# A change to a kernel

A Trainium2 kernel in raw Bass. Each change is traced through the code before it is run; then its result is given, and at the end why.

## The inputs

From the reference program:

~~~python
kernel_name = 'mk_xattn_ffn_d1_seqx_r8_46d9ff'
~~~

The reference program's inputs, by name, type and shape:

~~~text
x: float32 [64, 64, 128]
ctx_2048: float32 [64, 64, 256]
mask_BxS2_fk1: float32 [64, 64]
L0_xattn_W_src: float32 [256, 256]
L0_xattn_b_src: float32 [256]
L0_xattn_W_tgt: float32 [128, 128]
L0_xattn_b_tgt: float32 [128]
L0_xattn_W_out: float32 [128, 256]
L0_xattn_b_out: float32 [128]
L0_ffn_w_gate: float32 [352, 128]
L0_ffn_w_up: float32 [352, 128]
L0_ffn_w_down: float32 [128, 352]
~~~

## The kernel

This version passes the check below. Parts that the changes do not touch are left out, as marked.

~~~python
from contextlib import ExitStack
import concourse.bass as bass
from concourse import mybir
F32 = mybir.dt.float32
BF16 = mybir.dt.bfloat16
ALU = mybir.AluOpType
ACT = mybir.ActivationFunctionType
AX = mybir.AxisListType
P = 128
B, S, D = 64, 64, 128
C = 256
I = 352
H, HD = 8, 16
BLK = 16
TILES = 4
GT = TILES * P
NG = B * S // GT
NT = NG * TILES
PAIRS = H // 2
IP = 384
NB_X, NB_H = D // BLK, I // BLK
WP = 88
WR = I // WP
WBLK = 2 * WR * NB_X
WALL = WBLK + IP // BLK
UNITS = NT // 2
LAG = 7
EPS = 1e-5
BIG = 1e30
FLOOR = 1.0 + 2.0 ** -20
MAGIC = 2.0 ** 22
SIXTH_UP = (1.0 + 2.0 ** -22) / 6.0
TINY, TINY_UP = 1e-12, 1e-12 * (1.0 + 2.0 ** -22)
def on(g):
    return 0 <= g < NG
def evacuations():
    place = {}
    for m in range(NT + LAG + 1):
        if m % TILES == 1 and on(m // TILES + 1):
            place["x", m // TILES + 1] = len(place)
        if 0 <= m - LAG < NT:
            place["h", m - LAG] = len(place)
    return place
def xattn_ffn(nc, x, ctxT, mask_pairs, mask_rows, WsT, bkvq, WtT, WoT, bo, wg, wu, wd, out):
    with ExitStack() as ctx:
        def sb(name, shape, dt=F32):
            return ctx.enter_context(nc.sbuf_tensor(name, shape, dt))
        def sem(name):
            return ctx.enter_context(nc.semaphore(name))
# ... lines 50 to 63 left out
        wdT = sb("wdT", [P, 3, D])
        x_all = sb("x_all", [P, NT, D])
# ... lines 66 to 91 left out
        hh = [sb(f"hh{i}", [P, 2 * NB_H, BLK]) for i in range(2)]
        amh = [sb(f"amh{i}", [P, 2 * NB_H]) for i in range(2)]
        uph = sb("uph", [P, 2 * NB_H])
        ivh = [sb(f"ivh{i}", [P, 2 * NB_H]) for i in range(2)]
        sch = [sb(f"sch{i}", [P, 2 * NB_H]) for i in range(4)]
        wq_y, wq_a, wq_u = (sb(n, [P, WALL, BLK]) for n in ("wq_y", "wq_a", "wq_u"))
        yh, rh = ([w[:, i * 2 * NB_H:(i + 1) * 2 * NB_H, :] for i in range(2)] for w in (wq_y, wq_u))
        hq = [sb(f"hq{i}", [P, 2, IP]) for i in range(2)]
        hT = [sb(f"hT{i}", [P, 3, P]) for i in range(2)]
        sg = [mask_bc[:, 2 * GT + i * I:2 * GT + (i + 1) * I] for i in range(2)]
        uh = mask_bc[:, 2 * GT + 2 * I:2 * GT + 4 * I].rearrange("p (t i) -> p t i", t=2)
        y_out = [mask_bc[:, s * GT:(s + 1) * GT].rearrange("p (t d) -> p t d", t=TILES) for s in range(2)]
        wq_am, wq_nsc, wq_up, wq_iv = (sb(n, [P, WALL]) for n in ("wq_am", "wq_nsc", "wq_up", "wq_iv"))
        warm = sb("warm", [P, TILES])
        a_pair = ctx.enter_context(nc.psum_tensor("a_pair", [P, 2, 512], F32))
        bank = {i: ctx.enter_context(nc.psum_tensor(f"bank{i}", [P, 512], F32)) for i in (0, 1, 4, 5, 6, 7)}
        banks = [a_pair[:, i - 2, :] if i in (2, 3) else bank[i] for i in range(8)]
        s_bank, av_bank, o_bank, w0, w1 = banks[0:4], banks[4], banks[5], banks[6], banks[7]
        gu_bank, ah, d_bank, t_bank = (w0, w1, av_bank), a_pair[:, :, 0:I], o_bank, banks[0:2]
        last_av = banks[1]
        ld_x = [sem(f"ld_x{g}") for g in range(NG)]
        ld_c = [sem(f"ld_c{g}") for g in range(NG)]
        ld_m = [sem(f"ld_m{g}") for g in range(NG)]
        ld_ws, ld_wt, ld_b, ld_o, ld_fw, ld_mb = (sem(n) for n in ("ld_ws", "ld_wt", "ld_b", "ld_o", "ld_fw", "ld_mb"))
        out_d = [sem(f"out_d{s}") for s in range(2)]
        c_zero, c_id, c_sel, c_head, c_bk, mb_zero, v_zero, hq_zero, w_zero, nm_ok, bo_pe, bo_ok = (
            sem(n) for n in ("c_zero", "c_id", "c_sel", "c_head", "c_bk", "mb_zero", "v_zero", "hq_zero",
                             "w_zero", "nm_ok", "bo_pe", "bo_ok"))
        w_t, w_sb, wam_ok, wup_ok, wiv_ok, wy_ok, wa_ok, wu_ok, wr_ok, wq_ok = (
            sem(n) for n in ("w_t", "w_sb", "wam_ok", "wup_ok", "wiv_ok", "wy_ok", "wa_ok", "wu_ok", "wr_ok", "wq_ok"))
        stat1, aggr1, var1, nm1_ok, rstd1, nb1_ok, xn_ok, xb_ok = (
            sem(n) for n in ("stat1", "aggr1", "var1", "nm1_ok", "rstd1", "nb1_ok", "xn_ok", "xb_ok"))
        pe_xnT, pe_k, pe_q, pe_v, pe_s, pe_mm, pe_T, pe_av, pe_rd, pe_o = (
            sem(n) for n in ("pe_xnT", "pe_k", "pe_q", "pe_v", "pe_s", "pe_mm", "pe_T", "pe_av", "pe_rd", "pe_o"))
        xnT_ok, k_ok, qm_ok, v_ok, mx_ok, p_ok, sum_ok, rd_ok, rb_ok, pT_ok, av_ok, updT_ok, x2_ok = (
            sem(n) for n in ("xnT_ok", "k_ok", "qm_ok", "v_ok", "mx_ok", "p_ok", "sum_ok", "rd_ok", "rb_ok", "pT_ok",
                             "av_ok", "updT_ok", "x2_ok"))
        stat2, aggr2, var2, nm2_ok, rstd2, xn2_ok, am2_ok, sc2_ok, up2_ok, iv2_ok, y2_ok, a2_ok, u2_ok, r2_ok, xq_ok = (
            sem(n) for n in ("stat2", "aggr2", "var2", "nm2_ok", "rstd2", "xn2_ok", "am2_ok", "sc2_ok", "up2_ok",
                             "iv2_ok", "y2_ok", "a2_ok", "u2_ok", "r2_ok", "xq_ok"))
        pe_x0, x0_ok, pe_t, t_ok, pe_g, pe_u, pe_dn = (
            sem(n) for n in ("pe_x0", "x0_ok", "pe_t", "t_ok", "pe_g", "pe_u", "pe_dn"))
        sg_ok, h_ok, amh_ok, uph_ok, ivh_ok, sch_ok, yh_ok, ah_ok, uh_ok, rh_ok, hq_ok, yo_ok = (
            sem(n) for n in ("sg_ok", "h_ok", "amh_ok", "uph_ok", "ivh_ok", "sch_ok", "yh_ok", "ah_ok",
                             "uh_ok", "rh_ok", "hq_ok", "yo_ok"))
        x_tiles = x.rearrange("(n p) d -> p n d", p=P)
        out_tiles = out.rearrange("(n p) d -> p n d", p=P)
        cT_halves = ctxT.rearrange("(c p) t -> p c t", p=P)
        t_place = evacuations()
        def tiles(g):
            return slice(g * TILES, (g + 1) * TILES)
        def past(eng, semaphore, value):
            if value > 0:
                eng.wait_ge(semaphore, value)
        block = ctx.enter_context(nc.Block())
        @block.sync
        def _(sp):
            def load_x(g):
                sp.dma_start(x_all[:, tiles(g), :], x_tiles[:, tiles(g), :]).then_inc(ld_x[g], 16)
            def load_c(g):
                past(sp, pe_v, g - 3)
                sp.dma_start(cT[g % 4][:, :, :], cT_halves[:, :, g * GT:(g + 1) * GT]).then_inc(ld_c[g], 16)
            def load_m(g):
                t = slice(g * GT, (g + 1) * GT)
                sp.dma_start(mask_bc[:, t], mask_rows[:, t].to_broadcast([P, GT])).then_inc(ld_m[g], 16)
            def store(g):
                sp.wait_ge(yo_ok, g + 1)
                sp.dma_start(out_tiles[:, tiles(g), :], y_out[g % 2][:, :, :]).then_inc(out_d[g % 2], 16)
            load_x(0)
            load_c(0)
            load_x(1)
            load_m(0)
            sp.wait_ge(mb_zero, 1)
            for p in range(PAIRS):
                sp.dma_start(mask_b[32 * p:32 * p + 2, :, :].rearrange("b n s -> b (n s)"), mask_pairs).then_inc(ld_mb, 16)
            sp.wait_ge(w_zero, 2)
            for r, w in ((0, wg), (1, wu)):
                sp.dma_start(w_all[0:WP, r * WBLK // 2:(r + 1) * WBLK // 2, :].rearrange("p (r n) k -> p r (n k)", r=WR),
                             w.rearrange("(r p) k -> p r k", p=WP)).then_inc(ld_fw, 16)
            sp.dma_start(w_all[:, WBLK:WBLK + NB_H, :].rearrange("p n k -> p (n k)"), wd).then_inc(ld_fw, 16)
            load_c(1)
            load_x(2)
            sp.dma_start(woT[:, :, :], WoT.rearrange("(c p) o -> p c o", p=P)).then_inc(ld_o, 16)
            sp.dma_start(b_out[:, 0, :], bo.to_broadcast([P, D])).then_inc(ld_o, 16)
            load_m(1)
            load_x(3)
            load_c(2)
            load_m(2)
            for g in range(3, NG):
                if g + 1 < NG:
                    load_x(g + 1)
                load_m(g)
                load_c(g)
            for g in range(NG):
                store(g)
            for s in range(2):
                sp.wait_ge(out_d[s], 16 * (NG // 2))
        @block.gpsimd
        def _(pool):
            def rstd1_of(g):
                pool.wait_ge(aggr1, g + 1)
                nc.gpsimd.tensor_scalar(ve1[:, tiles(g)], mv1[:, tiles(g), 1], EPS, 1.0, ALU.add, ALU.mult).then_inc(var1, 1)
                nc.gpsimd.tensor_scalar(nm1[:, tiles(g)], mv1[:, tiles(g), 0], -1.0, 0.0, ALU.mult, ALU.add).then_inc(nm1_ok, 1)
                pool.wait_ge(var1, g + 1)
                nc.gpsimd.tensor_tensor(rs1[:, tiles(g)], ve1[:, tiles(g)], minus_half[:, :], ALU.pow).then_inc(rstd1, 1)
                pool.wait_ge(rstd1, g + 1)
                pool.wait_ge(nm1_ok, g + 1)
                nc.gpsimd.tensor_tensor(nb1[:, tiles(g)], nm1[:, tiles(g)], rs1[:, tiles(g)], ALU.mult).then_inc(nb1_ok, 1)
            def rstd2_of(g):
                pool.wait_ge(aggr2, g + 1)
                nc.gpsimd.tensor_scalar(ve2[:, tiles(g)], mv2[:, tiles(g), 1], EPS, 1.0, ALU.add, ALU.mult).then_inc(var2, 1)
                nc.gpsimd.tensor_scalar(nm2[:, tiles(g)], mv2[:, tiles(g), 0], -1.0, 0.0, ALU.mult, ALU.add).then_inc(nm2_ok, 1)
                pool.wait_ge(var2, g + 1)
                nc.gpsimd.tensor_tensor(rs2[:, tiles(g)], ve2[:, tiles(g)], minus_half[:, :], ALU.pow).then_inc(rstd2, 1)
            def xn2_of(g):
                pool.wait_ge(rstd2, g + 1)
                pool.wait_ge(nm2_ok, g + 1)
                pool.wait_ge(x2_ok, g + 1)
                past(pool, am2_ok, g)
                past(pool, y2_ok, g)
                for j in range(TILES):
                    n = g * TILES + j
                    last = nc.gpsimd.tensor_scalar(xn2[:, j * NB_X:(j + 1) * NB_X, :].rearrange("p n k -> p (n k)"),
                                                   x_all[:, n, :], nm2[:, n:n + 1], rs2[:, n:n + 1], ALU.add, ALU.mult)
                last.then_inc(xn2_ok, 1)
            def scales2_of(g):
                pool.wait_ge(am2_ok, g + 1)
                past(pool, iv2_ok, g)
                nc.gpsimd.tensor_scalar(up2[:, :], am2[:, :], SIXTH_UP, TINY_UP, ALU.mult, ALU.max).then_inc(up2_ok, 1)
                past(pool, xq_ok, g)
                nc.gpsimd.tensor_scalar(sc2[:, :], am2[:, :], -1.0 / 6.0, -TINY, ALU.mult, ALU.min).then_inc(sc2_ok, 1)
            def add_bias(g):
                pool.wait_ge(bo_ok, 1)
                pool.wait_ge(xn_ok, g + 1)
                xs = x_all[:, tiles(g), :]
                nc.gpsimd.tensor_tensor(xs, xs, b_out[:, :, :].to_broadcast([P, TILES, D]), ALU.add).then_inc(xb_ok, 1)
            def expand_reciprocals(g):
                pool.wait_ge(rd_ok, g + 1)
                past(pool, pe_rd, g)
                nc.gpsimd.tensor_copy(rden_bc[:, :, :].rearrange("r j (h d) -> r (j h) d", d=HD),
                                      rden[:, :, :, :].rearrange("r j p e -> r (j p e)").unsqueeze(2).to_broadcast(
                                          [P, TILES * H, HD])).then_inc(rb_ok, 1)
            def y_of(g):
                pool.wait_ge(iv2_ok, g + 1)
                past(pool, r2_ok, g)
                nc.gpsimd.tensor_tensor(y2[:, :, :], xn2[:, :, :],
                                        iv2[:, :].unsqueeze(2).to_broadcast([P, TILES * NB_X, BLK]),
                                        ALU.mult).then_inc(y2_ok, 1)
            def xq_of(g):
                pool.wait_ge(r2_ok, g + 1)
                pool.wait_ge(sc2_ok, g + 1)
                nc.gpsimd.tensor_tensor(xq_all[:, tiles(g), :].rearrange("p t (n k) -> p (t n) k", k=BLK),
                                        r2[:, :, :],
                                        sc2[:, :].unsqueeze(2).to_broadcast([P, TILES * NB_X, BLK]),
                                        ALU.mult).then_inc(xq_ok, 1)
            nc.gpsimd.memset(ident[:, :], 0.0).then_inc(c_zero, 1)
            nc.gpsimd.memset(neg_ident[:, :], 0.0).then_inc(c_zero, 1)
# ... lines 249 to 262 left out
            nc.gpsimd.tensor_scalar(neg_mask[:, tiles(0), :], mask_b[:, tiles(0), :], BIG, -BIG,
                                    ALU.mult, ALU.add).then_inc(nm_ok, 1)
            rstd1_of(1)
            nc.gpsimd.tensor_scalar(neg_mask[:, TILES:, :], mask_b[:, TILES:, :], BIG, -BIG,
                                    ALU.mult, ALU.add).then_inc(nm_ok, 1)
            for i in range(2):
                nc.gpsimd.memset(hq[i][:, :, I:IP], 0.0).then_inc(hq_zero, 1)
            rstd1_of(2)
            add_bias(0)
            def attn_step(k):
# ... lines 273 to 282 left out
                if k == 0:
                    pool.wait_ge(wiv_ok, 1)
                    nc.gpsimd.tensor_tensor(wq_y[:, :, :], w_all[:, :, :],
                                            wq_iv[:, :].unsqueeze(2).to_broadcast([P, WALL, BLK]),
                                            ALU.mult).then_inc(wy_ok, 1)
                if k == 3:
                    pool.wait_ge(wr_ok, 1)
                    nc.gpsimd.tensor_tensor(w_all[:, :, :], wq_u[:, :, :],
                                            wq_nsc[:, :].unsqueeze(2).to_broadcast([P, WALL, BLK]),
                                            ALU.mult).then_inc(wq_ok, 1)
                if on(g4):
                    y_of(g4)
# ... lines 295 to 302 left out
            def y_unit(u):
                i = u % 2
                pool.wait_ge(ivh_ok, u + 1)
                pool.wait_ge(h_ok, 2 * u + 2)
                past(pool, rh_ok, u - 1)
                nc.gpsimd.tensor_tensor(yh[i][:, :, :], hh[i][:, :, :],
                                        ivh[i][:, :].unsqueeze(2).to_broadcast([P, 2 * NB_H, BLK]),
                                        ALU.mult).then_inc(yh_ok, 1)
            def h_scales(u):
                pool.wait_ge(amh_ok, u + 1)
                past(pool, hq_ok, u - 3)
                nc.gpsimd.tensor_scalar(sch[u % 4][:, :], amh[u % 2][:, :], -1.0 / 6.0, -TINY,
                                        ALU.mult, ALU.min).then_inc(sch_ok, 1)
            def hq_unit(u):
                i = u % 2
                pool.wait_ge(rh_ok, u + 1)
                pool.wait_ge(sch_ok, u + 1)
                past(pool, pe_t, t_place["h", 2 * u - 3] + 1 if u >= 2 else 0)
                nc.gpsimd.tensor_tensor(hq[i][:, :, 0:I].rearrange("p t (n k) -> p t n k", k=BLK),
                                        rh[i][:, :, :].rearrange("p (t n) k -> p t n k", t=2),
                                        sch[u % 4][:, :].rearrange("p (t n) -> p t n", t=2).unsqueeze(3).to_broadcast(
                                            [P, 2, NB_H, BLK]),
                                        ALU.mult).then_inc(hq_ok, 1)
            for u in range(UNITS + 2):
                if 0 <= u - 2:
                    hq_unit(u - 2)
                if u == 5:
                    xq_of(NG - 2)
                if u < UNITS:
                    h_scales(u)
                    y_unit(u)
                if u == 0:
                    xq_of(NG - 3)
                if u == 1:
                    scales2_of(NG - 2)
                if u == 2:
                    y_of(NG - 2)
                if u == 5:
                    rstd2_of(NG - 1)
                if u == 6:
                    xn2_of(NG - 1)
                if u == 7:
                    scales2_of(NG - 1)
                if u == 8:
# ... lines 347 to 350 left out
        def _(act):
            def normalise1(g):
                act.wait_ge(nb1_ok, g + 1)
                act.wait_ge(ld_x[g], 16)
                past(act, pe_xnT, g - 1)
                for j in range(TILES):
                    n = g * TILES + j
                    last = nc.scalar.activation(xn[g % 2][:, j, :], x_all[:, n, :], ACT.Identity,
                                                bias=nb1[:, n:n + 1], scale=rs1[:, n:n + 1])
                last.then_inc(xn_ok, 1)
            def v_evac(g):
                s = g % 2
                act.wait_ge(pe_v, g + 1)
                past(act, pe_av, g - 1)
                act.wait_ge(v_zero, 2)
                vp = w0[:, :].rearrange("r (t p e d) -> r t p e d", t=TILES, p=PAIRS, e=2)
                for b in range(2):
                    for e in range(2):
                        last = nc.scalar.copy(val[s][64 * e:64 * e + 64, :, b, :, HD * e:HD * (e + 1)],
                                              vp[64 * b:64 * b + 64, :, :, e, :])
                last.then_inc(v_ok, 1)
            def av_evac(g):
                act.wait_ge(pe_av, g + 1)
                past(act, updT_ok, g)
                nc.scalar.copy(updU[:, :], (av_bank if g < NG - 1 else last_av)[:, :]).then_inc(av_ok, 1)
            def xnT_evac(g):
                act.wait_ge(pe_xnT, g + 1)
                past(act, pe_o, g - 2)
                nc.scalar.copy(xnT[g % 3][:, :], w0[:, :]).then_inc(xnT_ok, 1)
            def k_evac(g, e):
                act.wait_ge(pe_k, g + 1)
                past(act, pe_s, g - 1)
                act.wait_ge(c_bk, 1)
                evac = nc.scalar.activation(k_bd[g % 2][:, e, :], w1[:, :], ACT.Identity,
                                            bias=bk_of[:, e:e + 1], scale=head_of[:, e:e + 1])
                evac.then_inc(k_ok, 1)
            def exp(g, p):
                n = g * PAIRS + p
                act.wait_ge(pe_mm, n + 1)
                past(act, pe_T, n + 1 - 2 * PAIRS)
                past(act, sum_ok, n + 1 - 2 * PAIRS)
                nc.scalar.activation(prob[g % 2][p][:, :, :].rearrange("p j c -> p (j c)"), s_bank[p][:, :], ACT.Exp,
                                     scale=float(HD) ** -0.5).then_inc(p_ok, 1)
            def probT_evac(g, p):
                act.wait_ge(pe_T, g * PAIRS + p + 1)
                past(act, pe_av, g)
                nc.scalar.copy(probT[p][:, :, :].rearrange("p j c -> p (j c)"), s_bank[p][:, :]).then_inc(pT_ok, 1)
            def y2_abs(g):
                act.wait_ge(y2_ok, g + 1)
                past(act, r2_ok, g)
                nc.scalar.activation(a2[:, :, :], y2[:, :, :], ACT.Abs, scale=MAGIC).then_inc(a2_ok, 1)
            def weight_evac(c):
                act.wait_ge(w_t, c + 1)
                if c < 2:
                    nc.scalar.copy(guT[:, c, :], av_bank[:, 0:I]).then_inc(w_sb, 1)
                else:
                    nc.scalar.copy(wdT[:, :, :].rearrange("p c n -> p (c n)"), av_bank[:, 0:IP]).then_inc(w_sb, 1)
            def x0_evac():
                act.wait_ge(pe_x0, 1)
                nc.scalar.copy(xqT[0][:, :], w1[:, :]).then_inc(x0_ok, 1)
            def silu(n):
                act.wait_ge(pe_g, n + 1)
                past(act, h_ok, n - 1)
                nc.scalar.activation(sg[n % 2][:, :], gu_bank[2 * n % 3][:, 0:I], ACT.Silu).then_inc(sg_ok, 1)
            act.dma_start(wsT[:, :, :], WsT.rearrange("(c p) o -> p c o", p=P)).then_inc(ld_ws, 16)
            act.dma_start(b_kvq[:, :], bkvq).then_inc(ld_b, 16)
# ... lines 417 to 420 left out
            def attn_step(k):
# ... lines 422 to 454 left out
                if k == 1:
                    act.wait_ge(wy_ok, 1)
                    nc.scalar.activation(wq_a[:, :, :], wq_y[:, :, :], ACT.Abs, scale=MAGIC).then_inc(wa_ok, 1)
                if on(g4) and g4 < NG - 3:
                    y2_abs(g4)
            for k in range(NG + 1):
                attn_step(k)
            def h_abs(u):
                act.wait_ge(yh_ok, u + 1)
                past(act, rh_ok, u)
                nc.scalar.activation(ah, yh[u % 2][:, :, :].rearrange("p (t n) k -> p t (n k)", t=2), ACT.Abs,
                                     scale=MAGIC).then_inc(ah_ok, 1)
            def xqT_evac(g):
                place = t_place["x", g]
                act.wait_ge(pe_t, place + 1)
                past(act, pe_u, (g - 1) * TILES)
                nc.scalar.copy(xqT[g % 2][:, :], t_bank[place % 2][:, :]).then_inc(t_ok, 1)
            def hT_evac(n):
                place = t_place["h", n]
                act.wait_ge(pe_t, place + 1)
                past(act, pe_dn, n - 1)
                nc.scalar.copy(hT[n % 2][:, :, :].rearrange("p c t -> p (c t)"),
                               t_bank[place % 2][:, 0:IP]).then_inc(t_ok, 1)
            for m in range(NT + LAG + 1):
                if m < NT:
                    silu(m)
                if m == 0:
                    av_evac(NG - 1)
                if m % TILES == 1 and on(m // TILES + 1):
                    xqT_evac(m // TILES + 1)
                if m == 0:
                    y2_abs(NG - 3)
                if m == 8:
                    y2_abs(NG - 2)
                if m == 19:
                    y2_abs(NG - 1)
                if 0 <= m - LAG < NT:
                    hT_evac(m - LAG)
                if m % 2 and 0 <= (m - 3) // 2 < UNITS:
                    h_abs((m - 3) // 2)
        @block.vector
        def _(dve):
            nc.vector.memset(mask_b[:, :, :], 0.0).then_inc(mb_zero, 1)
            nc.vector.memset(w_all[64:P, 0:WBLK, :], 0.0).then_inc(w_zero, 1)
            nc.vector.memset(w_all[:, WBLK + NB_H:WALL, :], 0.0).then_inc(w_zero, 1)
            def stats(g, st, mv, st_ok, ag_ok):
                for j in range(TILES):
                    n = g * TILES + j
                    last = nc.vector.bn_stats(st[:, n, :], x_all[:, n, :])
                last.then_inc(st_ok, 1)
                dve.wait_ge(st_ok, g + 1)
                for j in range(TILES):
                    n = g * TILES + j
                    last = nc.vector.bn_aggr(mv[:, n, :], st[:, n, :])
                last.then_inc(ag_ok, 1)
            def stats1(g):
                dve.wait_ge(ld_x[g], 16)
                stats(g, st1, mv1, stat1, aggr1)
            def stats2(g):
                dve.wait_ge(x2_ok, g + 1)
                stats(g, st2, mv2, stat2, aggr2)
            def q_masked(g):
                dve.wait_ge(pe_q, g + 1)
                dve.wait_ge(ld_m[g], 16)
                if g == 0:
                    dve.wait_ge(ld_b, 16)
                past(dve, pe_s, g - 1)
                nc.vector.scalar_tensor_tensor(out=q_m[g % 2][:, :], in0=w0[:, :], scalar=b_q,
                                               in1=mask_bc[:, g * GT:(g + 1) * GT],
                                               op0=ALU.add, op1=ALU.mult).then_inc(qm_ok, 1)
            def row_max(g, p):
                n = g * PAIRS + p
                dve.wait_ge(pe_s, g + 1)
                past(dve, pe_mm, n + 1 - PAIRS)
                nc.vector.tensor_reduce(mx[p][:, :, :].rearrange("r j e -> r (j e)"),
                                        s_bank[p][:, :].rearrange("r (h s) -> r h s", s=S),
                                        AX.X, ALU.max).then_inc(mx_ok, 1)
            def row_sum(g, p):
                dve.wait_ge(p_ok, g * PAIRS + p + 1)
                past(dve, rd_ok, g)
                nc.vector.tensor_reduce(den[:, :, p, :], prob[g % 2][p][:, :, :].rearrange("r j (e s) -> r j e s", e=2),
                                        AX.X, ALU.add).then_inc(sum_ok, 1)
            def reciprocals(g):
                dve.wait_ge(sum_ok, (g + 1) * PAIRS)
                past(dve, rb_ok, g)
                nc.vector.reciprocal(rden[:, :, :, :], den[:, :, :, :]).then_inc(rd_ok, 1)
            def update(g):
                dve.wait_ge(av_ok, g + 1)
                dve.wait_ge(pe_rd, g + 1)
                past(dve, pe_o, g)
                nc.vector.tensor_tensor(updT[:, :], o_bank[:, :], updU[:, :], ALU.mult).then_inc(updT_ok, 1)
            def x2_add(g):
                dve.wait_ge(pe_o, g + 1)
                dve.wait_ge(xb_ok, g + 1)
                xs = x_all[:, tiles(g), :]
                nc.vector.tensor_tensor(xs, o_bank[:, :].rearrange("p (t d) -> p t d", t=TILES), xs, ALU.add).then_inc(x2_ok, 1)
            def block_max(g):
                dve.wait_ge(xn2_ok, g + 1)
                past(dve, up2_ok, g)
                past(dve, sc2_ok, g)
                nc.vector.tensor_reduce(am2[:, :], xn2[:, :, :], AX.X, ALU.max,
                                        apply_absolute_value=True).then_inc(am2_ok, 1)
            def block_reciprocal(g):
                dve.wait_ge(up2_ok, g + 1)
                past(dve, y2_ok, g)
                nc.vector.reciprocal(iv2[:, :], up2[:, :]).then_inc(iv2_ok, 1)
            def s3_round(g):
                dve.wait_ge(a2_ok, g + 1)
                dve.wait_ge(y2_ok, g + 1)
                nc.vector.scalar_tensor_tensor(out=u2[:, :, :], in0=a2[:, :, :], scalar=FLOOR * MAGIC, in1=y2[:, :, :],
                                               op0=ALU.max, op1=ALU.add).then_inc(u2_ok, 1)
                dve.wait_ge(u2_ok, g + 1)
                past(dve, xq_ok, g)
                nc.vector.scalar_tensor_tensor(out=r2[:, :, :], in0=a2[:, :, :], scalar=FLOOR * MAGIC, in1=u2[:, :, :],
                                               op0=ALU.max, op1=ALU.subtract).then_inc(r2_ok, 1)
            def weights_scales():
                dve.wait_ge(ld_fw, 16 * 3)
                dve.wait_ge(w_zero, 2)
                nc.vector.tensor_reduce(wq_am[:, :], w_all[:, :, :], AX.X, ALU.max,
                                        apply_absolute_value=True).then_inc(wam_ok, 1)
                dve.wait_ge(wam_ok, 1)
                nc.vector.tensor_scalar(wq_up[:, :], wq_am[:, :], SIXTH_UP, TINY_UP, ALU.mult, ALU.max).then_inc(wup_ok, 1)
                nc.vector.tensor_scalar(wq_nsc[:, :], wq_am[:, :], -1.0 / 6.0, -TINY, ALU.mult, ALU.min).then_inc(wam_ok, 1)
                dve.wait_ge(wup_ok, 1)
                nc.vector.reciprocal(wq_iv[:, :], wq_up[:, :]).then_inc(wiv_ok, 1)
            def weights_round():
                dve.wait_ge(wa_ok, 1)
                nc.vector.scalar_tensor_tensor(out=wq_u[:, :, :], in0=wq_a[:, :, :], scalar=FLOOR * MAGIC,
                                               in1=wq_y[:, :, :], op0=ALU.max, op1=ALU.add).then_inc(wu_ok, 1)
                dve.wait_ge(wu_ok, 1)
                nc.vector.scalar_tensor_tensor(out=wq_u[:, :, :], in0=wq_a[:, :, :], scalar=FLOOR * MAGIC,
                                               in1=wq_u[:, :, :], op0=ALU.max, op1=ALU.subtract).then_inc(wr_ok, 1)
            dve.wait_ge(c_id, 3)
            for p in range(1, PAIRS):
                nc.vector.tensor_copy(sel[32 * p:32 * p + 2, :, :], sel[0:2, :, :]).then_inc(c_sel, 1)
            nc.vector.tensor_reduce(head_of[:, :], ident[:, :].rearrange("r (q e d) -> r e q d", e=2, d=HD),
                                    AX.XY, ALU.add).then_inc(c_head, 1)
            stats1(0)
            dve.wait_ge(c_head, 1)
            dve.wait_ge(ld_b, 16)
            nc.vector.tensor_scalar(bk_of[:, :], head_of[:, :], b_k, None, ALU.mult).then_inc(c_bk, 1)
            stats1(1)
            def attn_step(k):
# ... lines 598 to 610 left out
                if k == 0:
                    dve.wait_ge(bo_pe, 1)
                    dve.wait_ge(ld_o, 32)
                    nc.vector.tensor_tensor(b_out[:, 0, :], o_bank[:, 0:D], b_out[:, 0, :], ALU.add).then_inc(bo_ok, 1)
                    weights_scales()
                    stats1(2)
# ... lines 617 to 637 left out
            def h_product(n):
                u, t = n // 2, n % 2
                dve.wait_ge(sg_ok, n + 1)
                dve.wait_ge(pe_u, n + 1)
                past(dve, yh_ok, u - 1)
                nc.vector.tensor_tensor(hh[u % 2][:, t * NB_H:(t + 1) * NB_H, :].rearrange("p n k -> p (n k)"),
                                        gu_bank[(2 * n + 1) % 3][:, 0:I], sg[n % 2][:, :], ALU.mult).then_inc(h_ok, 1)
            def h_max(u):
                dve.wait_ge(h_ok, 2 * u + 2)
                past(dve, sch_ok, u - 1)
                nc.vector.tensor_reduce(amh[u % 2][:, :], hh[u % 2][:, :, :], AX.X, ALU.max,
                                        apply_absolute_value=True).then_inc(amh_ok, 1)
            def h_reciprocal(u):
                dve.wait_ge(amh_ok, u + 1)
                past(dve, ivh_ok, u)
                nc.vector.tensor_scalar(uph[:, :], amh[u % 2][:, :], SIXTH_UP, TINY_UP, ALU.mult, ALU.max).then_inc(uph_ok, 1)
                dve.wait_ge(uph_ok, u + 1)
                past(dve, yh_ok, u - 1)
                nc.vector.reciprocal(ivh[u % 2][:, :], uph[:, :]).then_inc(ivh_ok, 1)
            def h_round(u):
                i = u % 2
                dve.wait_ge(ah_ok, u + 1)
                dve.wait_ge(yh_ok, u + 1)
                past(dve, rh_ok, u)
                nc.vector.scalar_tensor_tensor(out=uh, in0=ah, scalar=FLOOR * MAGIC,
                                               in1=yh[i][:, :, :].rearrange("p (t n) k -> p t (n k)", t=2),
                                               op0=ALU.max, op1=ALU.add).then_inc(uh_ok, 1)
                dve.wait_ge(uh_ok, u + 1)
                past(dve, hq_ok, u - 1)
                nc.vector.scalar_tensor_tensor(out=rh[i][:, :, :].rearrange("p (t n) k -> p t (n k)", t=2), in0=ah,
                                               scalar=FLOOR * MAGIC, in1=uh,
                                               op0=ALU.max, op1=ALU.subtract).then_inc(rh_ok, 1)
            def residual(g):
                dve.wait_ge(pe_dn, (g + 1) * TILES)
                past(dve, out_d[g % 2], 16 * (g // 2))
                nc.vector.tensor_tensor(y_out[g % 2][:, :, :], d_bank[:, :].rearrange("p (t d) -> p t d", t=TILES),
                                        x_all[:, tiles(g), :], ALU.add).then_inc(yo_ok, 1)
            for m in range(NT + LAG + 2):
                if m < NT:
                    h_product(m)
                if m < NT and (m - LAG) % TILES == 0 and on((m - LAG) // TILES - 1):
                    residual((m - LAG) // TILES - 1)
                if m == 0:
                    s3_round(NG - 3)
                if m % 2 == 0 and 0 <= m // 2 - 2 < UNITS:
                    h_round(m // 2 - 2)
                if m % 2 and m < NT:
                    h_max(m // 2)
                    h_reciprocal(m // 2)
                if m == 0:
                    update(NG - 1)
                if m == 3:
                    x2_add(NG - 1)
                if m == 4:
                    block_max(NG - 2)
                if m == 6:
                    block_reciprocal(NG - 2)
                if m == 9:
                    s3_round(NG - 2)
                if m == 11:
                    stats2(NG - 1)
                if m == 15:
                    block_max(NG - 1)
                if m == 17:
                    block_reciprocal(NG - 1)
                if m == 20:
                    s3_round(NG - 1)
                if m >= NT and (m - LAG) % TILES == 0 and on((m - LAG) // TILES - 1):
                    residual((m - LAG) // TILES - 1)
        @block.tensor
        def _(pe):
            def bias_of_values():
                pe.wait_ge(ld_o, 32)
                pe.wait_ge(ld_b, 16)
                nc.tensor.matmul(o_bank[:, 0:D], b_v.to_broadcast([P, P]), woT[:, 1, :],
                                 start=True, stop=True).then_inc(bo_pe, 1)
            def scores(g):
                s = g % 2
                pe.wait_ge(qm_ok, g + 1)
                pe.wait_ge(k_ok, 2 * g + 2)
                pe.wait_ge(nm_ok, 1 if g == 0 else 2)
                pe.wait_ge(c_sel, PAIRS - 1)
                past(pe, pT_ok, g * PAIRS)
                for p in range(PAIRS):
                    r = slice(32 * p, 32 * p + 2)
                    nc.tensor.matmul(s_bank[p][:, :], sel[r, :, :].rearrange("r b s -> r (b s)"),
                                     neg_mask[r, tiles(g), :].unsqueeze(2).to_broadcast([2, TILES, 2, S]),
# ... lines 725 to 734 left out
            def minus_max(g, p):
                pe.wait_ge(mx_ok, g * PAIRS + p + 1)
                nc.tensor.matmul(s_bank[p][:, :], neg_ident[:, :],
                                 mx[p][:, :, :].rearrange("r j e -> r (j e)").unsqueeze(2).to_broadcast([P, 2 * TILES, S]),
                                 start=False, stop=True, skip_group_check=True).then_inc(pe_mm, 1)
            def prob_transpose(g, p):
                pe.wait_ge(p_ok, g * PAIRS + p + 1)
                for j in range(TILES):
                    last = nc.tensor.transpose(s_bank[p][:, j * P:(j + 1) * P], prob[g % 2][p][:, j, :], ident[:, :])
                last.then_inc(pe_T, 1)
# ... lines 745 to 757 left out
            def spread_reciprocals(g):
                pe.wait_ge(rb_ok, g + 1)
                past(pe, x2_ok, g)
                pe.wait_ge(bo_ok, 1)
                for j in range(TILES):
                    last = nc.tensor.transpose(o_bank[:, j * P:(j + 1) * P], rden_bc[:, j, :], ident[:, :])
                last.then_inc(pe_rd, 1)
            def xn_transpose(g):
                pe.wait_ge(xn_ok, g + 1)
                past(pe, v_ok, g)
                for j in range(TILES):
                    last = nc.tensor.transpose(w0[:, j * P:(j + 1) * P], xn[g % 2][:, j, :], ident[:, :])
                last.then_inc(pe_xnT, 1)
            def k_project(g):
                pe.wait_ge(ld_ws, 16)
                pe.wait_ge(ld_c[g], 16)
                past(pe, k_ok, 2 * g)
                for c in range(2):
                    last = nc.tensor.matmul(w1[:, :], wsT[:, c, 0:D], cT[g % 4][:, c, :], start=(c == 0), stop=(c == 1))
                last.then_inc(pe_k, 1)
            def q_project(g):
                pe.wait_ge(ld_wt, 16)
                pe.wait_ge(xnT_ok, g + 1)
                nc.tensor.matmul(w0[:, :], wtT[:, :], xnT[g % 3][:, :], start=True, stop=True).then_inc(pe_q, 1)
            def v_project(g, half):
                pe.wait_ge(qm_ok, g + 1)
                for j in (2 * half, 2 * half + 1):
                    for c in range(2):
                        last = nc.tensor.matmul(w0[:, j * P:(j + 1) * P], cT[g % 4][:, c, j * P:(j + 1) * P],
                                                wsT[:, c, D:2 * D], start=(c == 0), stop=(c == 1))
                if half:
                    last.then_inc(pe_v, 1)
            def out_project(g):
                pe.wait_ge(updT_ok, g + 1)
                for j in range(TILES):
                    t = slice(j * P, (j + 1) * P)
                    nc.tensor.matmul(o_bank[:, t], xnT[g % 3][:, t], woT[:, 0, :], start=True, stop=False)
                    last = nc.tensor.matmul(o_bank[:, t], updT[:, t], woT[:, 1, :], start=False, stop=True)
                last.then_inc(pe_o, 1)
# ... lines 797 to 810 left out
            def x0_transpose():
                pe.wait_ge(xq_ok, 1)
                pe.wait_ge(k_ok, 2 * NG)
                for j in range(TILES):
                    last = nc.tensor.transpose(w1[:, j * P:(j + 1) * P], xq_all[:, j, :], ident[:, :])
                last.then_inc(pe_x0, 1)
            def xq_transpose(g):
                place = t_place["x", g]
                pe.wait_ge(xq_ok, g + 1)
                pe.wait_ge(pT_ok, NT)
                past(pe, t_ok, place - 1)
                for j in range(TILES):
                    last = nc.tensor.transpose(t_bank[place % 2][:, j * P:(j + 1) * P], xq_all[:, g * TILES + j, :], ident[:, :])
                last.then_inc(pe_t, 1)
            def gate_up(n):
                g, j = n // TILES, n % TILES
# ... lines 827 to 831 left out
                if n == 1:
                    pe.wait_ge(av_ok, NG - 1)
                if g > 0:
                    pe.wait_ge(t_ok, t_place["x", g] + 1)
                past(pe, h_ok, n - 1)
                nc.tensor.matmul(gu_bank[2 * n % 3][:, 0:I], xqT[g % 2][:, t], guT[:, 0, :],
                                 start=True, stop=True).then_inc(pe_g, 1)
                past(pe, sg_ok, n)
                nc.tensor.matmul(gu_bank[(2 * n + 1) % 3][:, 0:I], xqT[g % 2][:, t], guT[:, 1, :],
                                 start=True, stop=True).then_inc(pe_u, 1)
            def h_transpose(n):
                place, u = t_place["h", n], n // 2
                pe.wait_ge(hq_ok, u + 1)
                pe.wait_ge(hq_zero, 2)
                past(pe, t_ok, place - 1)
                for c in range(3):
                    last = nc.tensor.transpose(t_bank[place % 2][:, c * P:(c + 1) * P],
                                               hq[u % 2][:, n % 2, c * P:(c + 1) * P], ident[:, :])
                last.then_inc(pe_t, 1)
            def down(n):
                g, j = n // TILES, n % TILES
                pe.wait_ge(t_ok, t_place["h", n] + 1)
                if j == 0:
                    past(pe, yo_ok, g)
                    pe.wait_ge(x2_ok, NG)
                    pe.wait_ge(w_sb, 3)
                for c in range(3):
                    last = nc.tensor.matmul(d_bank[:, j * P:(j + 1) * P], hT[n % 2][:, c, :], wdT[:, c, :],
                                            start=(c == 0), stop=(c == 2))
                last.then_inc(pe_dn, 1)
            pe.wait_ge(c_id, 3)
            def attn_step(k):
                g1, g2, g3 = k, k - 1, k - 2
                if on(g2):
                    scores(g2)
                if on(g3):
                    attend(g3)
                    spread_reciprocals(g3)
                if k == 0:
                    k_project(0)
# ... lines 872 to 918 left out
def kernel(x, ctx_2048, mask_BxS2_fk1, L0_xattn_W_src, L0_xattn_b_src, L0_xattn_W_tgt, L0_xattn_b_tgt,
# ... lines 920 to 941 left out
    args = [nc.dram_tensor(f"in_{n}", a.shape, mybir.dt.from_np(a.dtype), kind="ExternalInput").ap()
            for n, a in arrays.items()]
    out = nc.dram_tensor("out_y", (B * S, D), F32, kind="ExternalOutput").ap()
# ... lines 945 to 948 left out
~~~

## The check

Each version is built for the chip and then run in the instruction-level simulator with its race detector on. The run must end, and the outputs must be finite and agree with the reference within bounds. A version can fail by a data race, a semaphore race, a deadlock, NaN or inf, wrong values, a read of memory that it has not written, or a refusal by the build. The simulator fills memory that was never written with NaN and refuses most reads of bytes that still belong to an earlier tile. The race detector takes semaphore waits and drains, with what follows from them, as order. Queue order serves between TensorE's matmuls and transposes, except in the row-tile case below; on another engine it does not order a compute instruction's write after an earlier compute instruction's read, whatever the distance. It also counts as data races, when nothing orders them, two engines on one PSUM bank and 32-partition quadrant, reads included; two matmuls from different row tiles of one tiling mode into one bank and quadrant; and two Pool instructions in which different Q7 cores both read or both write the same 16 partitions, the cores being counted from each operand's start partition. A wait on an engine's compute instruction covers its earlier compute instructions. Most reads of SBUF or PSUM bytes last written under another tensor's name are refused, padding included.

## Change 1, to the kernel above

~~~diff
--- before.py
+++ after.py
@@ -24,6 +24,8 @@
 WBLK = 2 * WR * NB_X
 WALL = WBLK + IP // BLK
 UNITS = NT // 2
+LAST_U = UNITS - 1
+D_BY_ACT = (NG - 3, NG - 2)
 LAG = 7
 EPS = 1e-5
 BIG = 1e30
@@ -109,6 +111,7 @@
         s_bank, av_bank, o_bank, w0, w1 = banks[0:4], banks[4], banks[5], banks[6], banks[7]
         gu_bank, ah, d_bank, t_bank = (w0, w1, av_bank), a_pair[:, :, 0:I], o_bank, banks[0:2]
         last_av = banks[1]
+        at_bank, last_d = (w1, av_bank), (w0, w0, w0, banks[2])
         ld_x = [sem(f"ld_x{g}") for g in range(NG)]
         ld_c = [sem(f"ld_c{g}") for g in range(NG)]
         ld_m = [sem(f"ld_m{g}") for g in range(NG)]
@@ -131,9 +134,12 @@
                              "iv2_ok", "y2_ok", "a2_ok", "u2_ok", "r2_ok", "xq_ok"))
         pe_x0, x0_ok, pe_t, t_ok, pe_g, pe_u, pe_dn = (
             sem(n) for n in ("pe_x0", "x0_ok", "pe_t", "t_ok", "pe_g", "pe_u", "pe_dn"))
-        sg_ok, h_ok, amh_ok, uph_ok, ivh_ok, sch_ok, yh_ok, ah_ok, uh_ok, rh_ok, hq_ok, yo_ok = (
+        sg_ok, h_ok, amh_ok, uph_ok, ivh_ok, sch_ok, yh_ok, ah_ok, uh_ok, rh_ok, hq_ok, d_ok = (
             sem(n) for n in ("sg_ok", "h_ok", "amh_ok", "uph_ok", "ivh_ok", "sch_ok", "yh_ok", "ah_ok",
-                             "uh_ok", "rh_ok", "hq_ok", "yo_ok"))
+                             "uh_ok", "rh_ok", "hq_ok", "d_ok"))
+        yt_ok, at_ok, ut_ok, rt_ok = (sem(n) for n in ("yt_ok", "at_ok", "ut_ok", "rt_ok"))
+        hqt_ok = [sem(f"hqt_ok{t}") for t in range(2)]
+        yo_ok = [sem(f"yo_ok{g}") for g in range(NG)]
         x_tiles = x.rearrange("(n p) d -> p n d", p=P)
         out_tiles = out.rearrange("(n p) d -> p n d", p=P)
         cT_halves = ctxT.rearrange("(c p) t -> p c t", p=P)
@@ -155,8 +161,12 @@
                 t = slice(g * GT, (g + 1) * GT)
                 sp.dma_start(mask_bc[:, t], mask_rows[:, t].to_broadcast([P, GT])).then_inc(ld_m[g], 16)
             def store(g):
-                sp.wait_ge(yo_ok, g + 1)
+                sp.wait_ge(yo_ok[g], 1)
                 sp.dma_start(out_tiles[:, tiles(g), :], y_out[g % 2][:, :, :]).then_inc(out_d[g % 2], 16)
+            def store_last(part, t):
+                sp.wait_ge(yo_ok[NG - 1], part)
+                sp.dma_start(out_tiles[:, NT - TILES + t.start:NT - TILES + t.stop, :],
+                             y_out[1][:, t, :]).then_inc(out_d[1], 16)
             load_x(0)
             load_c(0)
             load_x(1)
@@ -182,10 +192,12 @@
                     load_x(g + 1)
                 load_m(g)
                 load_c(g)
-            for g in range(NG):
+            for g in range(NG - 1):
                 store(g)
-            for s in range(2):
-                sp.wait_ge(out_d[s], 16 * (NG // 2))
+            store_last(1, slice(0, TILES - 1))
+            store_last(2, slice(TILES - 1, TILES))
+            sp.wait_ge(out_d[0], 16 * (NG // 2))
+            sp.wait_ge(out_d[1], 16 * (NG // 2 + 1))
         @block.gpsimd
         def _(pool):
             def rstd1_of(g):
@@ -323,14 +335,40 @@
                                         sch[u % 4][:, :].rearrange("p (t n) -> p t n", t=2).unsqueeze(3).to_broadcast(
                                             [P, 2, NB_H, BLK]),
                                         ALU.mult).then_inc(hq_ok, 1)
+            def y_tile(t):
+                pool.wait_ge(ivh_ok, UNITS)
+                pool.wait_ge(h_ok, NT)
+                pool.wait_ge(rh_ok, LAST_U - 1)
+                b = slice(t * NB_H, (t + 1) * NB_H)
+                nc.gpsimd.tensor_tensor(yh[1][:, b, :], hh[1][:, b, :],
+                                        ivh[1][:, b].unsqueeze(2).to_broadcast([P, NB_H, BLK]), ALU.mult).then_inc(yt_ok, 1)
+            def hq_first_tile():
+                pool.wait_ge(rt_ok, 1)
+                pool.wait_ge(sch_ok, UNITS)
+                pool.wait_ge(pe_t, t_place["h", NT - 5] + 1)
+                nc.gpsimd.tensor_tensor(hq[1][:, 0, 0:I].rearrange("p (n k) -> p n k", k=BLK), rh[1][:, 0:NB_H, :],
+                                        sch[LAST_U % 4][:, 0:NB_H].unsqueeze(2).to_broadcast([P, NB_H, BLK]),
+                                        ALU.mult).then_inc(hqt_ok[0], 1)
+            def residual_sum(g):
+                pool.wait_ge(d_ok, D_BY_ACT.index(g) + 1)
+                ys = y_out[g % 2][:, :, :]
+                nc.gpsimd.tensor_tensor(ys, ys, x_all[:, tiles(g), :], ALU.add).then_inc(yo_ok[g], 1)
             for u in range(UNITS + 2):
-                if 0 <= u - 2:
+                if 0 <= u - 2 < LAST_U:
                     hq_unit(u - 2)
                 if u == 5:
                     xq_of(NG - 2)
                 if u < UNITS:
                     h_scales(u)
+                if u < LAST_U:
                     y_unit(u)
+                if u == LAST_U:
+                    y_tile(0)
+                    y_tile(1)
+                if u == UNITS + 1:
+                    hq_first_tile()
+                    residual_sum(D_BY_ACT[0])
+                    residual_sum(D_BY_ACT[1])
                 if u == 0:
                     xq_of(NG - 3)
                 if u == 1:
@@ -475,7 +513,18 @@
                 past(act, pe_dn, n - 1)
                 nc.scalar.copy(hT[n % 2][:, :, :].rearrange("p c t -> p (c t)"),
                                t_bank[place % 2][:, 0:IP]).then_inc(t_ok, 1)
+            def abs_tile(t):
+                act.wait_ge(yt_ok, t + 1)
+                act.wait_ge(h_ok, NT)
+                nc.scalar.activation(at_bank[t][:, 0:I], yh[1][:, t * NB_H:(t + 1) * NB_H, :].rearrange("p n k -> p (n k)"),
+                                     ACT.Abs, scale=MAGIC).then_inc(at_ok, 1)
+            def down_evac(g):
+                act.wait_ge(pe_dn, (g + 1) * TILES)
+                past(act, out_d[g % 2], 16 * (g // 2))
+                nc.scalar.copy(y_out[g % 2][:, :, :].rearrange("p t d -> p (t d)"), d_bank[:, :]).then_inc(d_ok, 1)
             for m in range(NT + LAG + 1):
+                if m >= NT and (m - LAG - 1) % TILES == 0 and (m - LAG - 1) // TILES - 1 in D_BY_ACT:
+                    down_evac((m - LAG - 1) // TILES - 1)
                 if m < NT:
                     silu(m)
                 if m == 0:
@@ -490,8 +539,11 @@
                     y2_abs(NG - 1)
                 if 0 <= m - LAG < NT:
                     hT_evac(m - LAG)
-                if m % 2 and 0 <= (m - 3) // 2 < UNITS:
+                if m % 2 and 0 <= (m - 3) // 2 < LAST_U:
                     h_abs((m - 3) // 2)
+                if m == 2 * LAST_U + 3:
+                    abs_tile(0)
+                    abs_tile(1)
         @block.vector
         def _(dve):
             nc.vector.memset(mask_b[:, :, :], 0.0).then_inc(mb_zero, 1)
@@ -671,16 +723,47 @@
                 dve.wait_ge(pe_dn, (g + 1) * TILES)
                 past(dve, out_d[g % 2], 16 * (g // 2))
                 nc.vector.tensor_tensor(y_out[g % 2][:, :, :], d_bank[:, :].rearrange("p (t d) -> p t d", t=TILES),
-                                        x_all[:, tiles(g), :], ALU.add).then_inc(yo_ok, 1)
+                                        x_all[:, tiles(g), :], ALU.add).then_inc(yo_ok[g], 1)
+            def residual_last(t):
+                dve.wait_ge(pe_dn, NT - TILES + t.stop)
+                dve.wait_ge(out_d[1], 16 * (NG // 2 - 1))
+                nc.vector.tensor_tensor(y_out[1][:, t, :],
+                                        last_d[t.start][:, t.start * D:t.stop * D].rearrange("p (t d) -> p t d", d=D),
+                                        x_all[:, NT - TILES + t.start:NT - TILES + t.stop, :],
+                                        ALU.add).then_inc(yo_ok[NG - 1], 1)
+            def round_tile(t):
+                b = slice(t * NB_H, (t + 1) * NB_H)
+                dve.wait_ge(at_ok, t + 1)
+                dve.wait_ge(yt_ok, t + 1)
+                dve.wait_ge(rh_ok, LAST_U)
+                nc.vector.scalar_tensor_tensor(out=uh[:, t, :], in0=at_bank[t][:, 0:I], scalar=FLOOR * MAGIC,
+                                               in1=yh[1][:, b, :].rearrange("p n k -> p (n k)"),
+                                               op0=ALU.max, op1=ALU.add).then_inc(ut_ok, 1)
+                dve.wait_ge(ut_ok, t + 1)
+                dve.wait_ge(hq_ok, LAST_U - 1)
+                nc.vector.scalar_tensor_tensor(out=rh[1][:, b, :].rearrange("p n k -> p (n k)"), in0=at_bank[t][:, 0:I],
+                                               scalar=FLOOR * MAGIC, in1=uh[:, t, :],
+                                               op0=ALU.max, op1=ALU.subtract).then_inc(rt_ok, 1)
+            def hq_last_tile():
+                dve.wait_ge(rt_ok, 2)
+                dve.wait_ge(sch_ok, UNITS)
+                dve.wait_ge(pe_t, t_place["h", NT - 5] + 1)
+                nc.vector.tensor_tensor(hq[1][:, 1, 0:I].rearrange("p (n k) -> p n k", k=BLK), rh[1][:, NB_H:, :],
+                                        sch[LAST_U % 4][:, NB_H:].unsqueeze(2).to_broadcast([P, NB_H, BLK]),
+                                        ALU.mult).then_inc(hqt_ok[1], 1)
             for m in range(NT + LAG + 2):
                 if m < NT:
                     h_product(m)
-                if m < NT and (m - LAG) % TILES == 0 and on((m - LAG) // TILES - 1):
+                if (m - LAG) % TILES == 0 and 0 <= (m - LAG) // TILES - 1 < D_BY_ACT[0]:
                     residual((m - LAG) // TILES - 1)
                 if m == 0:
                     s3_round(NG - 3)
-                if m % 2 == 0 and 0 <= m // 2 - 2 < UNITS:
+                if m % 2 == 0 and 0 <= m // 2 - 2 < LAST_U:
                     h_round(m // 2 - 2)
+                if m == 2 * LAST_U + 4:
+                    round_tile(0)
+                    round_tile(1)
+                    hq_last_tile()
                 if m % 2 and m < NT:
                     h_max(m // 2)
                     h_reciprocal(m // 2)
@@ -702,8 +785,8 @@
                     block_reciprocal(NG - 1)
                 if m == 20:
                     s3_round(NG - 1)
-                if m >= NT and (m - LAG) % TILES == 0 and on((m - LAG) // TILES - 1):
-                    residual((m - LAG) // TILES - 1)
+            residual_last(slice(0, TILES - 1))
+            residual_last(slice(TILES - 1, TILES))
         @block.tensor
         def _(pe):
             def bias_of_values():
@@ -841,7 +924,10 @@
                                  start=True, stop=True).then_inc(pe_u, 1)
             def h_transpose(n):
                 place, u = t_place["h", n], n // 2
-                pe.wait_ge(hq_ok, u + 1)
+                if u < LAST_U:
+                    pe.wait_ge(hq_ok, u + 1)
+                else:
+                    pe.wait_ge(hqt_ok[n % 2], 1)
                 pe.wait_ge(hq_zero, 2)
                 past(pe, t_ok, place - 1)
                 for c in range(3):
@@ -851,12 +937,20 @@
             def down(n):
                 g, j = n // TILES, n % TILES
                 pe.wait_ge(t_ok, t_place["h", n] + 1)
+                bank = d_bank if g < NG - 1 else last_d[j]
+                if n == NT - 1:
+                    pe.wait_ge(rh_ok, LAST_U)
                 if j == 0:
-                    past(pe, yo_ok, g)
+                    if g == NG - 1:
+                        pe.wait_ge(h_ok, NT)
+                    elif g - 1 in D_BY_ACT:
+                        pe.wait_ge(d_ok, 1)
+                    elif g > 0:
+                        pe.wait_ge(yo_ok[g - 1], 1)
                     pe.wait_ge(x2_ok, NG)
                     pe.wait_ge(w_sb, 3)
                 for c in range(3):
-                    last = nc.tensor.matmul(d_bank[:, j * P:(j + 1) * P], hT[n % 2][:, c, :], wdT[:, c, :],
+                    last = nc.tensor.matmul(bank[:, j * P:(j + 1) * P], hT[n % 2][:, c, :], wdT[:, c, :],
                                             start=(c == 0), stop=(c == 2))
                 last.then_inc(pe_dn, 1)
             pe.wait_ge(c_id, 3)
~~~

### Trace

1. Hunks. Constants: NG = 8, NT = 32, UNITS = 16, NB_H = 22, so LAST_U = 15 and D_BY_ACT = (5, 6).
- Banks: `at_bank` = (bank 7, bank 4). `last_d` = (bank 6 three times, `banks[2]`).
- Semaphores: `yo_ok` becomes one per group. New are `d_ok`, `yt_ok`, `at_ok`, `ut_ok`, `rt_ok`, `hqt_ok[0..1]`.
- SP: `store` for groups 0 to 6, two `store_last`, new final counts.
- Pool: `y_tile`, `hq_first_tile`, `residual_sum`; unit 15 leaves `y_unit` and `hq_unit`.
- ACT: `abs_tile`, `down_evac`; `h_abs(15)` removed.
- DVE: `residual` for groups 0 to 4 only; `residual_last`, `round_tile`, `hq_last_tile`.
- PE: `h_transpose` waits on `hqt_ok` for unit 15; `down` gets a new bank and new waits.
`gate_up`, `attn_step` and the end of the PE block, which fixes the PE issue order of `down`, are partly left out and are not guessed at.

2. `t_place`. `("h", n)` is placed at m = n + 7, and `("x", g)` at m = 1, 5, ..., 25 for g = 1 to 7. For n ≥ 18 all seven x entries come earlier, so `t_place["h", n]` = n + 7: h24 = 31, h27 = 34, h31 = 38.

3. The wait before overwriting `d_bank`. With j = 0, `down` by group:
- g = 1 to 5: `g - 1` is 0 to 4, so `yo_ok[g - 1] >= 1`, given by DVE `residual(g - 1)` at m = 11, 15, 19, 23, 27.
- g = 6: `g - 1` = 5 is in D_BY_ACT, so `d_ok >= 1`, given by `down_evac(5)`.
- g = 7: `h_ok >= 32`, writing bank 6, not `d_bank`.
Does `d_ok, 1` need to be 2 for some group? Only g = 6 takes that branch, since g = 7 is caught first. Bank 5 is not written after group 6.

4. `down_evac` in the ACT loop, m = 0 to 39. The condition `(m - 8) % 4 == 0`, m ≥ 32, gives m = 32 (g = 5) and m = 36 (g = 6). At m = 32 it waits `pe_dn >= 24`; `down(23)` needs `hT_evac(23)`, issued at m = 30. `hT_evac(24)` at m = 31 waits `pe_dn >= 23` only. `hT_evac(25)` at m = 32 follows `down_evac(5)` and waits `pe_dn >= 24`. `hT_evac(26)` at m = 33 waits `pe_dn >= 25`, which is `down(24)`, released by `d_ok` from m = 32. At m = 36 `pe_dn >= 28` needs `hT_evac(27)` from m = 34. No cycle appears on the ACT side.

5. `y_out` reuse by ACT. `down_evac(5)` waits `out_d[1] >= 32` (stores 1, 3); `down_evac(6)` waits `out_d[0] >= 48` (stores 0, 2, 4). Store 5 follows `yo_ok[5]`, which follows `d_ok`, so it cannot fill those counts early. `residual_sum` waits `d_ok` 1 and 2, reads what ACT wrote under `mask_bc`, and reads `x_all`, ordered by `x2_ok >= NG` through PE, `pe_dn`, `d_ok`. All operands are SBUF starting at partition 0, legal for Pool.

6. `residual_last`. It waits `out_d[1] >= 48` (stores 1, 3, 5). The two `store_last` increments follow `yo_ok[7]`, so follow that wait. Part 1 waits `pe_dn >= 31` and reads bank 6 columns 0:384; `down(31)` meanwhile writes `banks[2]` columns 384:512, another bank. Part 2 waits `pe_dn >= 32` and reads `banks[2][:, 384:512]`, written under `a_pair`. The final count is 48 + 32 = 80 = 16 × 5, and `out_d[0]` = 64. The two last stores share `out_d[1]`, waited only at the full 80.

7. Banks of group 7. `gu_bank[2n % 3]`: n = 30 has gate bank 6, up bank 7; n = 31 has gate index 62 % 3 = 2 (bank 4), up index 63 % 3 = 0 (bank 6). `h_product(31)` reads bank 6, and `down(28)` waits `h_ok >= 32`, which also covers `silu(30)` through `sg_ok`. `down(31)` writes bank 2, last read by `h_round(14)`, and waits `rh_ok >= 15`; that round waited `ah_ok >= 15`, covering the ACT write.

8. `abs_tile` at m = 33. It writes bank 7 (read by `h_product(30)`) and bank 4 (read by `silu(31)`, written by PE), after `h_ok >= 32`; `h_product(31)` waited `sg_ok >= 32` and `pe_u >= 32`. `round_tile(0)` reads bank 7 while `abs_tile(1)` writes bank 4: different banks. `round_tile(t)` waits `at_ok >= t + 1`.

9. `y_tile`. It writes `yh[1]`, last read by `h_round(13)` and `h_abs(13)`; `rh_ok >= 14` covers both. `ivh_ok >= 16` and `h_ok >= 32` cover its inputs. Do dropped `yh_ok` counts starve a wait? `h_product(30, 31)` and `h_reciprocal(15)` wait `yh_ok >= 14`, `h_round(14)` waits 15, and 15 units are issued.

10. `round_tile`. It writes `uh[:, t]`, read by `h_round(14)`, covered by `rh_ok >= 15`. It writes `rh[1]`, read by `hq_unit(13)`, covered by `hq_ok >= 14`. `round_tile(1)` writes `rh[1][:, 22:44]` while Pool reads `rh[1][:, 0:22]`, disjoint bytes. Each instruction takes one PSUM input.

11. Writes to `hq[1]`. The removed `hq_unit(15)` waited `rh_ok >= 16`, `sch_ok >= 16` and `pe_t >= t_place["h", 2u - 3] + 1` = `t_place["h", 27] + 1` = 35. `hq[1]` was last read by unit 13: `h_transpose(26)` reads slot 0, `h_transpose(27)` slot 1. The new waits use `NT - 5` = 27, so `pe_t >= 35`, the completion of `h_transpose(27)`, covering both slots. The earlier write by `hq_unit(13)` precedes those transposes through `hq_ok >= 14`. Padding columns 352:384 keep the `hq_zero` memset.

12. Pool order and deadlock. At u = 15: `hq_unit(13)`, `h_scales(15)`, both `y_tile`. At u = 16: `hq_unit(14)` needs `rh_ok >= 15` from DVE m = 32, which needs `h_abs(14)` at ACT m = 31. At u = 17: `hq_first_tile` needs `rt_ok >= 1`, DVE m = 34, needing `abs_tile(0)` at ACT m = 33, after `hT_evac(26)`; that needs `hq_ok >= 14` and `down(24)`, neither depending on unit 15. `residual_sum(5)` follows, releasing store 5 for `residual_last`. `down_evac(5)` needs store 3, from `residual(3)` at DVE m = 23; `down_evac(6)` needs `residual(4)` at m = 27. `residual_sum(6)` needs `pe_dn >= 28`, independent of later Pool work. Every printed wait has a producer ahead of it.

13. Pool neighbours. `y_tile(0)` and `y_tile(1)`, and the two `residual_sum`, use operands all starting at partition 0, so each core keeps its own 16 partitions. `hq_unit(14)` and `hq_first_tile` write different `hq` buffers. On DVE, `residual_last` parts write disjoint `y_out[1]` tiles, and part 2's write does not touch the tiles stored by `store_last(1, ...)`.

14. Semaphore ambiguity. `yo_ok[7]` takes two increments from DVE in order; `hqt_ok` is split per engine; `yo_ok[5]`, `yo_ok[6]` have one increment each. `d_ok`, `at_ok`, `yt_ok`, `rt_ok` each come from one engine.

15. Weighing. No printed access was found without a covering wait, and no cycle of waits was found. The riskiest new access is `down(28)` overwriting bank 6 just after the last up product, closed by `pe.wait_ge(h_ok, NT)`; next is the write of `hq[1]`, closed by `pe_t >= t_place["h", NT - 5] + 1`. No SBUF space is added, and the net growth of thirteen semaphores is the remaining exposure. The version is expected to pass.

Verdict before the run: it passes the check (chance of passing: 77 in 100).

### Result

The version passed the check. It also gave the right result on a Trainium2 chip.

## Why change 1 passed

A near version failed with a data race:

~~~text
PsumBankConflict: PSUM bank conflict (core 0): DVE READ(bank6) and the earlier PE WRITE(bank6) both use PSUM bank 6, partitions 0-31, and nothing orders them: the earlier instruction is PE instruction #1220 and engine DVE is only synchronized with PE instructions through #1217.
Prior Instruction I-4052 :  PE Matmult out=[dt.float32@bank6_set+384:[[512, 128], [1, 128]]] in=[dt.float32@wdT_set+256:[[384, 128], [1, 128]], dt.float32@hT1_set+256:[[384, 128], [1, 128]]] start_tensor_calc=False stop_tensor_calc=True tile_size=(128, 128) tile_position=(0, 0)  update:S[pe_dn]++1
[cut]
~~~

From that version to this one:

~~~diff
--- before.py
+++ after.py
@@ -112,5 +112,5 @@
         gu_bank, ah, d_bank, t_bank = (w0, w1, av_bank), a_pair[:, :, 0:I], o_bank, banks[0:2]
         last_av = banks[1]
-        at_bank, last_d = (w1, av_bank), w0
+        at_bank, last_d = (w1, av_bank), (w0, w0, w0, banks[2])
         ld_x = [sem(f"ld_x{g}") for g in range(NG)]
         ld_c = [sem(f"ld_c{g}") for g in range(NG)]
@@ -729,5 +729,5 @@
                 dve.wait_ge(out_d[1], 16 * (NG // 2 - 1))
                 nc.vector.tensor_tensor(y_out[1][:, t, :],
-                                        last_d[:, t.start * D:t.stop * D].rearrange("p (t d) -> p t d", d=D),
+                                        last_d[t.start][:, t.start * D:t.stop * D].rearrange("p (t d) -> p t d", d=D),
                                         x_all[:, NT - TILES + t.start:NT - TILES + t.stop, :],
                                         ALU.add).then_inc(yo_ok[NG - 1], 1)
@@ -938,5 +938,7 @@
                 g, j = n // TILES, n % TILES
                 pe.wait_ge(t_ok, t_place["h", n] + 1)
-                bank = d_bank if g < NG - 1 else last_d
+                bank = d_bank if g < NG - 1 else last_d[j]
+                if n == NT - 1:
+                    pe.wait_ge(rh_ok, LAST_U)
                 if j == 0:
                     if g == NG - 1:
~~~

The easiest place to break was the split of the last group's residual. `residual_last(slice(0, TILES - 1))` waits `pe_dn >= 31` and `out_d[1] >= 48`, neither of which covers `down(31)`, and then reads `w0[:, 0:384]` (`bank6`), while `down(31)` may still be running. The deciding rule is in the Trainium skill, page "PSUM — Partial Sum Buffer": two engines on one bank and 32-partition quadrant collide even at disjoint columns, with wrong reads. The check counts this as a data race.

In the near version `last_d` was `w0` alone, so `down(31)` wrote `bank[:, 384:512]` of `bank6`. The message names I-4052, a matmul into `bank6_set+384` from `wdT_set+256` and `hT1_set+256` that increments `pe_dn`: the third matmul of `down(31)`. It is PE instruction #1220, and DVE was synchronized through #1217, three PE instructions earlier, which fits the end of `down(30)` that `pe_dn >= 31` covers. The message gives the other side as DVE READ(bank6), and its instruction line is cut. In the code it can only be the first `residual_last`: the earlier DVE reads of bank 6 precede `down(28)` through `h_ok >= 32`, and the second `residual_last` waits `pe_dn >= 32`.

`last_d = (w0, w0, w0, banks[2])` sends tile 3 to another bank, and `last_d[t.start]` reads it there after `pe_dn >= 32`. `banks[2]` holds, in columns 0:352, half of `ah`, which `h_round(14)` reads last; `pe.wait_ge(rh_ok, LAST_U)` orders the new write after it. The near version on a chip: not run.

The trace in hindsight. The forecast was right. Steps 6 and 7 decided it: the first `residual_last` reads bank 6 while `down(31)` writes `banks[2]`, guarded by `rh_ok >= 15`. Step 15 ranked `down(28)` and `hq[1]` as riskiest; the near version failed on the step 6 pair instead.

Step 15 is false in "net growth of thirteen semaphores": `d_ok` takes the place of the single `yo_ok`, and 4 + 2 + 8 are added, fourteen.

Steps 4 and 12 rested on the left-out PE issue order of `down`, `h_transpose` and `gate_up`. The pass settles the deadlock and semaphore-count doubts.

To carry over. When a PSUM evacuation is split so that early tiles are read before the last matmul group ends, and nothing orders that read and the later matmuls, check that the later matmuls write another bank or another 32-partition quadrant, not other columns of the same one, and that a wait covers the borrowed bank's last reader.
